# A change to a kernel

A Trainium2 kernel in raw Bass. Each change is traced through the code before it is run; then its result is given, and at the end why.

## The inputs

From the reference program:

~~~python
kernel_name = 'mk_decoder_preln_d2_seqx_r8_0beab3'
~~~

The reference program's inputs, by name, type and shape:

~~~text
x: float32 [4, 256, 256]
ctx_2048: float32 [4, 256, 256]
L0_attn_weight_qkv: float32 [384, 256]
L0_attn_weight_proj: float32 [256, 256]
L0_ffn_w1: float32 [1024, 256]
L0_ffn_w2: float32 [256, 1024]
L1_attn_W_dq: float32 [256, 64]
L1_attn_W_uq: float32 [64, 256]
L1_attn_q_ln_g: float32 [64]
L1_attn_q_ln_b: float32 [64]
L1_attn_W_dkv: float32 [256, 64]
L1_attn_W_ukv: float32 [64, 512]
L1_attn_kv_ln_g: float32 [64]
L1_attn_kv_ln_b: float32 [64]
L1_attn_W_o: float32 [256, 256]
L1_xattn_Wq: float32 [256, 256]
L1_xattn_bq: float32 [256]
L1_xattn_Wkv: float32 [256, 512]
L1_xattn_bkv: float32 [512]
L1_xattn_Wp: float32 [256, 256]
L1_xattn_bp: float32 [256]
L1_ffn_w_cls: float32 [64, 256]
L1_ffn_bias: float32 [64]
L1_ffn_w_gate_up: float32 [32, 256, 256]
L1_ffn_w_down: float32 [32, 128, 256]
~~~

## The kernel

This version passes the check below. Parts that the changes do not touch are left out, as marked.

~~~python
import concourse.bass as bass
from concourse import mybir
from contextlib import ExitStack
F32 = mybir.dt.float32
BF16 = mybir.dt.bfloat16
I16 = mybir.dt.int16
F16 = mybir.dt.float16
U32 = mybir.dt.uint32
ALU = mybir.AluOpType
ACT = mybir.ActivationFunctionType
AX = mybir.AxisListType
P = 128
NB, SEQ, D = 4, 256, 256
NT = NB * SEQ // P
KD = D // P
H, HD = 16, 16
FF = 1024
KF = FF // P
LOW = 64
# ... lines 20 to 33 left out
ROUND = 12582912.0
# ... lines 35 to 40 left out
def decoder_kernel(nc, x_in, ctx_in, ctxT_in, wqkvT_in, wprojT_in, w1T_in, w2T_in, wdq_in, wuq_in, qg_in, qb_in,
# ... lines 42 to 44 left out
    with es:
# ... lines 46 to 51 left out
        ps = es.enter_context(nc.psum_tensor("ps", [P, 8, 512], F32))
        X = sb("X", [P, NT, D])
        XN = sb("XN", [P, NT, D])
        XT = sb("XT", [P, KD, NT * P])
        AT = sb("AT", [P, NT, D])
# ... lines 57 to 61 left out
        roundc = sb("roundc", [P, 2])
        identf = sb("identf", [P, P])
# ... lines 64 to 80 left out
        wuv = sb("wuv", [P, D])
        lng = sb("lng", [P, 1])
        lnb = sb("lnb", [P, 1])
# ... lines 84 to 92 left out
        A = sb("A", [P, 16384])
# ... lines 94 to 99 left out
        V4 = A[:, 8192:12288].rearrange("p (t h c) -> p t h c", t=NT, h=H)
# ... lines 101 to 105 left out
        MM4 = AT[:, 0:4, :].rearrange("p t c -> p (t c)").rearrange("p (t c) -> p t c", t=NT)
        CN = A[:, 15360:16384].rearrange("p (t c) -> p t c", t=NT)
        CNT = XN[:, 0:4, :].rearrange("p t c -> p (t c)")
# ... lines 109 to 143 left out
        QXT = A[:, 4096:4352].bitcast(BF16).rearrange("p (s k c) -> p s k c", s=2, k=KD)
# ... lines 145 to 154 left out
        KV = sb("KV", [P, NT, 2 * D])
        kmax = sb("kmax", [P, NT, H])
        sk = sb("sk", [P, NT, H])
        rk = sb("rk", [P, NT, H])
        kpart_flat = sb("kpart", [P, NT * H * 4 * HD], BF16)
        kpart = kpart_flat[:, :].rearrange("p (t h a d) -> p t h a d", t=NT, h=H, a=4)
        kpart_rows = kpart_flat[:, :].rearrange("p (t c) -> p t c", t=NT)
        ktmp = sb("ktmp", [P, 2, D])
# ... lines 163 to 168 stand in the diff
        sq5 = sb("sq5", [P, NT, H])
        rq5 = sb("rq5", [P, NT, H])
        kv_flat = KV[:, :, :].rearrange("p t c -> p (t c)")
# ... lines 172 to 199 left out
        VL6 = onehot6[:, 6144:8192].rearrange("p (n t e c) -> p n t e c", n=4, t=NT, e=EG)
        slot_token = sb("slot_token", [P, NE], U32)
# ... lines 202 to 208 stand in the diff
            low_psum lstats_ready laggr_ready lrstd_ready cn_ready cnT_psum cnT_ready upq_psum upk_psum upq_ready upk_ready v4_psum v4_ready
            s4_psum max4_ready m4T_psum qm4_ready s4T_psum exp4_ready mask4_ready o4_psum oq4_ready norm4_step on4_ready
# ... lines 211 to 214 left out
        S = {n: sem(n) for n in names}
# ... lines 216 to 223 left out
        G4 = NB * 4
# ... lines 225 to 227 left out
        def bank4(kind, u):
            return 2 + SLOTS4.index((kind, u)) % 2
        def wait_bank4(eng, kind, u):
            i = SLOTS4.index((kind, u))
# ... lines 232 to 238 left out
        def ln(kind, t):
            return LN_ORDER.index((kind, t)) + 1
# ... lines 241 to 246 stand in the diff
            done, ahead = q >= 1, q + 2 < NT
            SIDE5 += [("at", q - 1)] * done + [("wo", q + 2)] * ahead + [("wp", q - 1)] * done + [("x4", q + 2)] * ahead
            SIDE5 += [("q5", q + 2)] * ahead + [("x5", q - 1)] * done + [("lg", q - 1)] * done
        SIDE_READ = {"at": "at5T_ready", "wp": "xp_ready", "wo": "xo_ready", "x5": "x5T_ready", "x4": "x4T_ready", "lg": "lg_ready", "q5": "uq5_ready"}
        def wait_side_read(eng, i):
            if 0 <= i < len(SIDE5):
                kind, t = SIDE5[i]
                eng.wait_ge(S[SIDE_READ[kind]], t + 1)
        def ye_count(e):
            return e + 1 + sum(c <= e for c in COMBINE)
        def wait_scattered(eng, e):
            j = SCATTER.index(e)
# ... lines 259 to 264 left out
        def score_products(eng, e, j, done, queries=range(4), keys=None):
            for iq in queries:
                eng.wait_ge(S["qkv_ready"], 2 * iq + j + 1)
                for ik in keys or range(iq + 1):
                    q = qkv_heads(2 * iq + j, 0, 64).rearrange("p g (r d) -> p g r d", d=HD)
                    k = qkv_heads(2 * ik + j, 64, HD).unsqueeze(2).to_broadcast([P, 4, 4, HD])
# ... lines 271 to 281 left out
        def _(sp):
# ... lines 283 to 291 left out
            sp.dma_start(wdown2[:, :, 0:LOW], wdq_in.rearrange("(k p) c -> p k c", p=P)).then_inc(S["low_loaded"], 16)
            sp.dma_start(wdown2[:, :, LOW:2 * LOW], wdkv_in.rearrange("(k p) c -> p k c", p=P)).then_inc(S["low_loaded"], 16)
            sp.wait_ge(S["pads_ready"], 4)
            sp.dma_start(wupq[0:LOW, :, :, 0:HD].rearrange("p g r c -> p (g r) c"), wuq_in.rearrange("l (h c) -> l h c", c=HD)).then_inc(S["low_loaded"], 16)
            sp.dma_start(wupk[LOW:P, :, :, 0:HD].rearrange("p g r c -> p (g r) c"), wukv_in[:, 0:D].rearrange("l (h c) -> l h c", c=HD)).then_inc(S["low_loaded"], 16)
            sp.dma_start(wuv[LOW:P, :], wukv_in[:, D:2 * D]).then_inc(S["low_loaded"], 16)
            for dst, src in ((lng[0:LOW, :], qg_in), (lng[LOW:P, :], kvg_in), (lnb[0:LOW, :], qb_in), (lnb[LOW:P, :], kvb_in)):
                sp.dma_start(dst, src.rearrange("(p a) -> p a", a=1)).then_inc(S["low_loaded"], 16)
            for r in range(4):
                sp.dma_start(woT4[32 * r:32 * r + HD, :, :], woT_in.rearrange("(g r d) c -> r d g c", g=4, r=4)[r]).then_inc(S["w_loaded"], 16)
            for dst, src in ((wq5, wq_in), (wp5, wp_in), (wclsT, wclsT_in)):
                sp.dma_start(dst[:, :, :], src.rearrange("(k p) c -> p k c", p=P)).then_inc(S["w_loaded"], 16)
            for dst, src in ((bqr, bq_in), (bpr, bp_in), (rbias, rbias_in)):
                sp.dma_start(dst[:, :], row(src)).then_inc(S["w_loaded"], 16)
            sp.wait_ge(S["pads_ready"], 5)
# ... lines 307 to 313 left out
                sp.dma_start(WD[:, e % WS, :], wdown_in[e, :, :]).then_inc(wg_loaded[e % 4], 16)
# ... lines 315 to 321 stand in the diff
                if t >= 2:
# ... lines 323 to 363 left out
        def _(pool):
# ... lines 365 to 389 left out
            for pad in (wupq[:, :, :, :], wupk[:, :, :, :], wuv[:, :], woT4[:, :, :]):
                g.memset(pad, 0.0).then_inc(S["pads_ready"], 1)
# ... lines 392 to 399 left out
            g.memset(zeros[:, :], 0.0).then_inc(S["pads_ready"], 1)
            g.memset(kpart[:, :, :, 3, :].rearrange("p t h d -> p (t h) d"), 0.0).then_inc(S["pads_ready"], 1)
# ... lines 402 to 407 left out
            for iq in (1, 2):
                off = iq * (iq + 1) // 2
                for ik in range(1, iq + 1):
                    pool.wait_ge(S["prod1_ready"], done)
                    first = prod[1][:, off, :] if ik == 1 else AT[:, 2 * iq + 1, :]
# ... lines 413 to 448 stand in the diff
                g.tensor_scalar(ve4[:, 2 * s:2 * s + 2], mv4[:, 2 * s:2 * s + 2, 1], EPS, None, ALU.add).then_inc(S["rstd_e"], 1)
                pool.wait_ge(S["rstd_e"], 8 + s + 1)
                g.tensor_tensor(rs4[:, 2 * s:2 * s + 2], ve4[:, 2 * s:2 * s + 2], neghalf[:, 0:2], ALU.pow).then_inc(S["lrstd_ready"], 1)
# ... lines 452 to 460 stand in the diff
                first = ln(kind, lo)
# ... lines 462 to 465 left out
            def ln_apply(kind, t):
                pool.wait_ge(S["rstd_ready"], 8 + ln(kind, t))
                g.tensor_scalar(XN[:, t, :], X[:, t, :], mv[:, t, 0:1], rstd[:, t:t + 1], ALU.subtract, ALU.mult).then_inc(S["xn_ready"], 1)
            def add_bp(t):
                pool.wait_ge(S["xn_ready"], 4 * NT + ln("q", t))
                g.tensor_tensor(X[:, t, :], X[:, t, :], bpr[:, :], ALU.add).then_inc(S["xbias_ready"], 1)
# ... lines 472 to 480 left out
            for q in range(NT + 1):
# ... lines 482 to 492 left out
                if q >= 1:
                    ln_rstd("r", q - 1, q)
                    if q < NT:
# ... lines 496 to 510 stand in the diff
            def gather(e):
# ... lines 512 to 518 left out
            def scatter(e):
                j = SCATTER.index(e)
# ... lines 521 to 535 left out
        def _(act):
# ... lines 537 to 540 left out
            for s in range(NT + 1):
                if s < NT:
                    copy_T(0, s, s)
                if s >= 1:
                    act.wait_ge(S["qkv_psum"], s)
                    a.activation(qkv[:, s - 1, :], ps[:, 2 + (s - 1) % 2, 0:384], ACT.Copy).then_inc(S["qkv_ready"], 1)
            def copy_kv(t):
                act.wait_ge(S["kv_psum"], t + 1)
                a.activation(KV[:, t, :], ps[:, 4 + t % 2, :], ACT.Copy).then_inc(S["kv_copied"], 1)
            for t in range(NT - 2):
                copy_kv(t)
                if t == 2:
                    act.wait_ge(S["step1"], SUB_READY)
                    a.activation(SC[:, :, :, :], SC[:, :, :, :], ACT.Exp, scale=0.25).then_inc(S["exp1_ready"], 1)
            act.wait_ge(S["wscale_ready"], 2)
            w_flat = [w1stage.rearrange("p k c -> p (k c)"), w2stage.rearrange("p k c -> p (k c)")]
            for w in range(2):
                a.activation(w_flat[w], w_flat[w], ACT.Identity, scale=wrec[:, w:w + 1], bias=roundc[:, 0:1]).then_inc(S["wq_step"], 1)
# ... lines 559 to 562 left out
            for w in range(2):
                act.wait_ge(S["wq_step"], w + 1)
                a.activation(w_flat[w], w_flat[w], ACT.Identity, bias=roundc[:, 1:2]).then_inc(S["wq_step"], 1)
            for i in range(NB):
                act.wait_ge(S["bias2_ready"], i + 1)
                if i >= 2:
                    act.wait_ge(S["out2_psum"], i - 1)
# ... lines 570 to 575 stand in the diff
                    act.wait_ge(S["qxT_psum"], s + 1)
                    a.activation(QXT[:, s % 2, :, :], ps[:, s % 2, 0:P].bitcast(BF16).rearrange("p (k c) -> p k c", k=KD), ACT.Copy).then_inc(S["qxT_ready"], 1)
                if 1 <= s <= NT:
# ... lines 579 to 582 left out
                    a.activation(G3[:, u % 2, :], ps[:, 2 + 2 * (u % 2):4 + 2 * (u % 2), :], ACT.Gelu_apprx_tanh,
                                 scale=dq3[:, u:u + 1]).then_inc(S["gelu_ready"], 1)
                if s >= 2:
                    u = s - 2
                    act.wait_ge(S["qhT_psum"], u + 1)
                    a.activation(QHT[:, u % 2, :, :], ps[:, 6, :].bitcast(BF16).rearrange("p (k c) -> p k c", k=KF), ACT.Copy).then_inc(S["qhT_ready"], 1)
# ... lines 589 to 607 stand in the diff
            def side_copy(slot, bank, lo, done):
                a.activation(XTs[:, slot, :, :], ps[:, bank, lo:lo + D].rearrange("p (k c) -> p k c", k=KD), ACT.Copy).then_inc(S[done], 1)
            for n in range(2 * G4):
# ... lines 611 to 614 left out
                a.activation(E4[n // 2 % 3][:, 2 * (n % 2):2 * (n % 2) + 2, :], ps[:, bank:bank + 2, 0:384], ACT.Exp, scale=0.25).then_inc(S["exp4_ready"], 1)
# ... lines 616 to 619 left out
            for n in range(U5 + LAG5 + H):
# ... lines 621 to 635 left out
                if at_unit(n, Q5_H) is not None and q + 2 < NT:
                    act.wait_ge(S["q5_psum"], q + 3)
                    a.activation(AT[:, q + 2, :], ps[:, bank, 0:D], ACT.Copy).then_inc(S["uq5_ready"], 1)
# ... lines 639 to 642 left out
                if at_unit(n, LG_H) is not None and q >= 1:
                    act.wait_ge(S["lg_psum"], q)
                    a.activation(LG5[:, q - 1, :], ps[:, bank, D:D + NROUTE], ACT.Copy).then_inc(S["lg_ready"], 1)
                if n < U5:
# ... lines 647 to 653 stand in the diff
                                 bias=b5[:, n % 4:n % 4 + 1], accum_out=sum5[:, n:n + 1]).then_inc(S["exp5_ready"], 1)
            route_exp(EARLY, NT, STEPS_B)
            a.activation(table[:, 2:3], neghalf[:, 0:1], ACT.Silu)
            for s in range(NE + 2):
                if s < NE:
# ... lines 659 to 661 left out
                    a.activation(XET[:, s % 2, :, :], ps[:, 0, 0:D].rearrange("p (k c) -> p k c", k=KD), ACT.Copy).then_inc(S["xeT_ready"], 1)
# ... lines 663 to 668 left out
                if s >= 2:
# ... lines 670 to 674 left out
                    if e >= 4 and e - 4 in COMBINE:
                        act.wait_ge(S["part_step"], 4 * COMBINE.index(e - 4) + 2)
                    a.activation(YE[:, e % 4, :], ps[:, 2, 0:D], ACT.Copy, scale=weight).then_inc(S["ye_ready"], 1)
# ... lines 678 to 683 left out
        def _(pe):
            T = nc.tensor
            pe.wait_ge(S["const_ready"], 17)
            def keep_warm(bank, count):
                for _ in range(count):
                    T.matmul(ps[:, bank, :], identb[:, :], identb[:, :].unsqueeze(1).to_broadcast([P, 4, P]), start=True, stop=True)
# ... lines 690 to 756 left out
            for s in range(NT + 2):
                if s < NT:
# ... lines 759 to 767 left out
                    elif s == 0:
                        pe.wait_ge(S["x_ready"], 2 * NT)
                    for n in range(2):
                        for k in range(KD):
                            last = T.matmul(ps[:, 2 + 2 * (s % 2) + n, :], QXT[:, s % 2, k, :], w1t[:, k, n * 512:(n + 1) * 512], start=(k == 0), stop=(k == KD - 1))
                    last.then_inc(S["h3_psum"], 1)
                if s >= 2:
                    u = s - 2
                    if s >= NT - 2:
                        keep_warm((s + 1) % 2, 5)
# ... lines 778 to 785 left out
                        pe.wait_ge(S["x_ready"], 2 * NT + u)
                    for k in range(KF):
# ... lines 788 to 794 stand in the diff
            keep_warm(0, 6)
            pe.wait_ge(S["low_loaded"], 16 * 9)
            for s in range(NT + 1):
                if s < NT:
# ... lines 799 to 831 stand in the diff
            def heads4(buf, g, b, lo, hi):
# ... lines 833 to 835 left out
            pe.wait_ge(S["v4_ready"], NT)
            pe.wait_ge(S["pads_ready"], 8)
            pe.wait_ge(S["vrow_ready"], 1)
            for i in range(G4):
# ... lines 840 to 844 left out
                for r in range(4):
                    T.matmul(ps[:, base + r, SEQ:2 * SEQ], identb[:, :], causal[:, :].unsqueeze(1).to_broadcast([P, 2, P]), start=True, stop=True)
# ... lines 847 to 851 left out
            for b in range(NB):
                pe.wait_ge(S["max4_ready"], 2 * (G4 - 1) if b < NB - 1 else 2 * G4)
                for t in range(2):
                    last = T.transpose(ps[:, b, t * P:(t + 1) * P], MM4[:, 2 * b + t, :], identf[:, :])
# ... lines 856 to 871 left out
            for i in range(G4 + 2):
# ... lines 873 to 884 left out
                if i >= 2:
# ... lines 886 to 895 left out
                    for r in range(4):
                        last = T.matmul(ps[32 * r:32 * r + 32, bank, P:SEQ], V4[:, 2 * b + 1, 4 * g + r, :], e[:, r, 0:P], start=False, stop=True)
# ... lines 898 to 913 left out
            def early_positions():
                pe.wait_ge(S["router_ready"], 1)
                T.matmul(ps[:, 3, 0:EARLY * NE], lower[:, :], mr6[:, 0:EARLY, :].rearrange("p t e -> p (t e)"), start=True, stop=False)
                for t in range(EARLY - 1):
                    later = EARLY - 1 - t
                    T.matmul(ps[:, 3, (t + 1) * NE:EARLY * NE], onesb[:, :], mr6[:, t:t + 1, :].to_broadcast([P, later, NE]), start=False, stop=(t == EARLY - 2))
                for t in range(EARLY):
# ... lines 921 to 927 stand in the diff
                if n < U5:
                    h, q = n % H, n // H
# ... lines 930 to 939 left out
                if LAG5 <= n < U5 + LAG5:
# ... lines 941 to 946 left out
                    for k in range(8):
                        done = T.matmul(ps[:, 6 + q % 2, h * HD:(h + 1) * HD], PT5h[:, m % YB, k, :], VI[:, k, h * HD:(h + 1) * HD], start=(k == 0), stop=(k == 7))
# ... lines 949 to 1064 left out
        def _(dve):
# ... lines 1066 to 1130 left out
            for j, rows in ((0, (1, 2, 3)), (1, (3,))):
                for iq in rows:
                    off = iq * (iq + 1) // 2
                    dve.wait_ge(S[f"prod{j}_ready"], (8, 12)[j] + off + iq + 1)
                    v.tensor_reduce(AT[:, 2 * iq + j, :], prod[j][:, off:off + iq + 1, :].rearrange("p s c -> p c s"),
                                    AX.X, ALU.add).then_inc(S["at_ready"], 1)
# ... lines 1137 to 1142 left out
            for s in range(NB + 2):
                if s < NB:
                    dve.wait_ge(S["s2_psum"], s + 1)
                    v.tensor_reduce(nm2[:, s % 2, :], ps[:, 2 + s % 2, :].rearrange("p (e c) -> p e c", e=2), AX.X, ALU.max, negate=True).then_inc(S["nm2_ready"], 1)
                    dve.wait_ge(S["nm2_ready"], s + 1)
                    v.tensor_scalar(b2[:, s % 2, :], nm2[:, s % 2, :], 1.0 / 16, None, ALU.mult).then_inc(S["bias2_ready"], 1)
                if 1 <= s <= NB:
                    i = s - 1
                    dve.wait_ge(S["exp2_ready"], 2 * (i + 1))
                    v.reciprocal(r2[:, i % 2, :], sum2[:, i % 2, :]).then_inc(S["r2_ready"], 1)
# ... lines 1153 to 1155 left out
                if s < 2:
                    dve.wait_ge(S["wq_step"], s + 3)
                    stage, dst = ((w1stage, w1t), (w2stage, w2t))[s]
# ... lines 1159 to 1171 stand in the diff
                    for j in range(2):
                        norm_stats(2, 2 * i + j, NT)
# ... lines 1174 to 1176 left out
            v.tensor_reduce(am3[:, :], XN[:, :, :], AX.X, ALU.max, apply_absolute_value=True).then_inc(S["dq3_step"], 1)
# ... lines 1178 to 1180 left out
            v.reciprocal(qs3[:, :], am3[:, :]).then_inc(S["dq3_step"], 1)
# ... lines 1182 to 1185 left out
            for s in range(NT + 1):
                if s < NT:
                    v.tensor_scalar(XN[:, s, :], XN[:, s, :], qs3[:, s:s + 1], ROUND, ALU.mult, ALU.add).then_inc(S["qx_step"], 1)
                if s >= 1:
                    dve.wait_ge(S["qx_step"], s)
                    v.tensor_scalar(QX[:, s - 1, :], XN[:, s - 1, :], -ROUND, None, ALU.add).then_inc(S["qx_ready"], 1)
            for s in range(NT + 1):
                if s < NT:
                    dve.wait_ge(S["gelu_ready"], s + 1)
                    g3 = G3[:, s % 2, :]
                    v.tensor_reduce(am3b[:, s:s + 1], g3, AX.X, ALU.max, apply_absolute_value=True).then_inc(S["am3_step"], 1)
# ... lines 1197 to 1199 left out
                    v.reciprocal(qs3b[:, s:s + 1], am3b[:, s:s + 1]).then_inc(S["am3_step"], 1)
# ... lines 1201 to 1204 left out
                    v.tensor_scalar(g3, g3, qs3b[:, s:s + 1], ROUND, ALU.mult, ALU.add).then_inc(S["qh_step"], 1)
                    dve.wait_ge(S["qh_step"], 2 * s + 1)
                    if s >= 2:
                        dve.wait_ge(S["qhT_psum"], s - 1)
                    v.tensor_scalar(QH[:, s % 2, :], g3, -ROUND, None, ALU.add).then_inc(S["qh_step"], 1)
                    dve.wait_ge(S["qh_step"], 2 * s + 2)
# ... lines 1211 to 1216 stand in the diff
                    v.scalar_tensor_tensor(X[:, u, :], ps[:, 7, 0:D], dq3b[:, u:u + 1], X[:, u, :], ALU.mult, ALU.add).then_inc(S["x_ready"], 1)
                if s >= 2:
                    norm_stats(3, s - 2, 2 * NT)
# ... lines 1220 to 1233 stand in the diff
                    for k in range(2):
                        v.bn_stats(st4[:, 2 * s + k, :], ps[:, 2 + s % 4, k * LOW:(k + 1) * LOW]).then_inc(S["lstats_ready"], 1)
# ... lines 1236 to 1241 stand in the diff
                        c = 2 * (s - 1) + k
# ... lines 1243 to 1252 stand in the diff
                sc = ps[:, 4 * (i % 2):4 * (i % 2) + 4, :]
                dve.wait_ge(S["s4_psum"], i + 1)
                for t, (lo, hi) in enumerate(((P + SEQ, 2 * SEQ), (P, P + SEQ))):
                    v.tensor_reduce(MM4[:, 2 * b + t, :].rearrange("p (r c) -> p r c", r=4)[:, :, HD + g], sc[:, :, lo:hi], AX.X, ALU.max, negate=True).then_inc(S["max4_ready"], 1)
            for b in range(NB):
                dve.wait_ge(S["m4T_psum"], b + 1)
                q = QT4[:, :, b * SEQ:(b + 1) * SEQ]
                v.tensor_tensor(q, q, ps[:, b, 0:SEQ].unsqueeze(1).to_broadcast([P, 4, SEQ]), ALU.add).then_inc(S["qm4_ready"], 1)
            def side_residual(t, bank, lo, psum, done):
                dve.wait_ge(S[psum], t + 1)
                v.tensor_tensor(X[:, t, :], X[:, t, :], ps[:, bank, lo:lo + D], ALU.add).then_inc(S[done], 1)
            def side_stats(kind, t, done, count):
                dve.wait_ge(S[done], count)
                v.bn_stats(stats[:, t, :], X[:, t, :]).then_inc(S["stats_ready"], 1)
                dve.wait_ge(S["stats_ready"], 4 * NT + ln(kind, t))
                v.bn_aggr(mv[:, t, :], stats[:, t, :]).then_inc(S["aggr_ready"], 1)
            def side_norm(kind, t):
                dve.wait_ge(S["rstd_ready"], 8 + ln(kind, t))
                v.tensor_scalar(XN[:, t, :], X[:, t, :], mv[:, t, 0:1], rstd[:, t:t + 1], ALU.subtract, ALU.mult).then_inc(S["xn_ready"], 1)
# ... lines 1272 to 1274 left out
            def query_scales(lo, hi, first):
                dve.wait_ge(S["uq5_ready"], hi)
                heads = AT[:, lo:hi, :].rearrange("p t (h d) -> p (t h) d", d=HD)
# ... lines 1278 to 1286 left out
            for u in range(G4):
# ... lines 1288 to 1300 left out
                        v.tensor_scalar(wp5[:, k, :], wp5[:, k, :], svrv[:, 0, k:k + 1], INT_AS_F16, ALU.mult, ALU.mult).then_inc(S["vscale_ready"], 1)
# ... lines 1302 to 1316 left out
                if u == 9:
# ... lines 1318 to 1323 left out
                    heads = AT[:, 0:2, :].rearrange("p t (h d) -> p (t h) d", d=HD)
# ... lines 1325 to 1362 left out
            def route_weights(lo, hi):
                total, zero, scale = s6[:, 2, lo:hi], s6[:, 3, lo:hi], s6[:, 4, lo:hi]
# ... lines 1365 to 1387 left out
            def list_diagonal(n):
                dve.wait_ge(S["grid_psum"], n + 1)
                grid = ps[:, 3, 256 + n * 64:320 + n * 64].rearrange("p (e c) -> p e c", e=EG)
                v.tensor_tensor(diag6[:, n % 2, :, :], grid, same6[:, :].unsqueeze(2).to_broadcast([P, EG, 8]), ALU.mult).then_inc(S["diag_ready"], 1)
            def tokens(n):
                dve.wait_ge(S["list_psum"], n + 1)
                found = ps[:, 3, n * 64:(n + 1) * 64].rearrange("p (e c) -> p e c", e=EG)
                v.tensor_tensor(pick6[:, n % 2, :, :], found, low6[:, :].unsqueeze(1).to_broadcast([P, EG, 8]), ALU.mult).then_inc(S["list_step"], 1)
                dve.wait_ge(S["list_step"], 3 * n + 3)
                v.tensor_reduce(list6[:, n % 2, :], pick6[:, n % 2, :, :], AX.X, ALU.add).then_inc(S["list_step"], 1)
# ... lines 1398 to 1400 left out
            for n in range(U5 + LAG5 + H):
                if n < U5:
                    h, q = n % H, n // H
                    dve.wait_ge(S["s5_psum"], n + 1)
                    v.tensor_reduce(nm5[:, n % 4:n % 4 + 1], ps[:, 2 * (n % 3):2 * (n % 3) + 2, :].rearrange("p a c -> p (a c)"), AX.X, ALU.max, negate=True).then_inc(S["max5_ready"], 1)
                    dve.wait_ge(S["max5_ready"], n + 1)
# ... lines 1407 to 1413 stand in the diff
                if n == U5:
# ... lines 1415 to 1419 left out
                if at_unit(n, 0) is not None and q >= 1:
                    dve.wait_ge(S["p5V_done"], q * H)
                    v.reciprocal(r5[:, :], sum5[:, (q - 1) * H:q * H]).then_inc(S["r5_ready"], 1)
                    dve.wait_ge(S["r5_ready"], q)
                    v.tensor_tensor(AT[:, q - 1, :].rearrange("p (h d) -> p h d", d=HD), ps[:, bank, 0:D].rearrange("p (h d) -> p h d", d=HD),
                                    r5[:, :].unsqueeze(2).to_broadcast([P, H, HD]), ALU.mult).then_inc(S["o5_ready"], 1)
# ... lines 1426 to 1519 left out
~~~

## The check

Each version is built for the chip and then run in the instruction-level simulator with its race detector on. The run must end, and the outputs must be finite and agree with the reference within bounds. A version can fail by a data race, a semaphore race, a deadlock, NaN or inf, wrong values, a read of memory that it has not written, or a refusal by the build. The simulator fills memory that was never written with NaN and refuses most reads of bytes that still belong to an earlier tile. The race detector takes semaphore waits and drains, with what follows from them, as order. Queue order serves between TensorE's matmuls and transposes, except in the row-tile case below; on another engine it does not order a compute instruction's write after an earlier compute instruction's read, whatever the distance. It also counts as data races, when nothing orders them, two engines on one PSUM bank and 32-partition quadrant, reads included; two matmuls from different row tiles of one tiling mode into one bank and quadrant; and two Pool instructions in which different Q7 cores both read or both write the same 16 partitions, the cores being counted from each operand's start partition. A wait on an engine's compute instruction covers its earlier compute instructions. Most reads of SBUF or PSUM bytes last written under another tensor's name are refused, padding included.

## Change 1, to the kernel above

~~~diff
--- before.py
+++ after.py
@@ -163,6 +163,7 @@
         vmax = sb("vmax", [P, D])
         vm2 = sb("vm2", [P, KD])
         svrv = sb("svrv", [P, 2, KD])
+        VABS = XT[:, :, :].rearrange("p k c -> p (k c)").rearrange("p (t c) -> p t c", t=NT)
         svb = AT[:, 4:6, :].rearrange("p t (a c) -> p (t a) c", a=2)
         svrow = AT[:, 6:8, :].rearrange("p t (a c) -> p (t a) c", a=2)
         VI = sb("VI", [P, NT, D], F16)
@@ -202,7 +203,7 @@
         names = """x_loaded w0_loaded ctx_loaded w_loaded w1_loaded w2_loaded low_loaded rows_ready
             const_ready pads_ready rstd_e rstd_ready stats_ready aggr_ready xn_ready x_ready tp_psum tp_ready
             qkv_psum qkv_ready prod0_ready prod1_ready step1 exp1_ready at_ready proj_psum
-            kv_psum kv_copied kscale_ready kq_step vmax_ready vstat_psum vscale_ready vrow_ready vint_ready
+            kv_psum kv_copied vabs_ready kscale_ready quant_step vmax_ready vstat_psum vscale_ready vrow_ready quant_round
             wabs_ready wtot_psum wscale_ready wq_step w_ternary
             s2_psum nm2_ready bias2_ready exp2_ready r2_ready attn2_ready out2_psum
             dq3_step qx_step qx_ready qxT_psum qxT_ready h3_psum gelu_ready am3_step qh_step qh_ready qhT_psum qhT_ready out3_psum
@@ -241,6 +242,18 @@
         def at_unit(n, h):
             q, rest = (n - LAG5) // H, (n - LAG5) % H
             return q if n >= LAG5 and rest == h else None
+        STEP_ORDER = [("v", t) for t in range(NT)] + [("k", t) for t in range(NT)]
+        for s in range(NT + 2):
+            STEP_ORDER += [(kind, s - i) for i, kind in enumerate(("scale", "rest", "last")) if 0 <= s - i < NT]
+        ROUND_ORDER = []
+        for s in range(NT + 1):
+            ROUND_ORDER += [("v_up", s)] * (s < NT) + [("v_int", s - 1)] * (s >= 1)
+        for s in range(NT + 3):
+            ROUND_ORDER += [(kind, s - i) for kind, i in (("k_up", 0), ("part0", 1), ("k_int", 0), ("part1", 2), ("part2", 3)) if 0 <= s - i < NT]
+        def stepped(kind, t):
+            return STEP_ORDER.index((kind, t)) + 1
+        def rounded(kind, t):
+            return ROUND_ORDER.index((kind, t)) + 1
         AT_H, WO_H, WP_H, X4_H, Q5_H, X5_H, LG_H = 2, 4, 6, 8, 10, 12, 14
         SIDE5 = []
         for q in range(NT + 1):
@@ -315,7 +328,7 @@
             sp.wait_ge(S["out3_psum"], NT)
             sp.wait_ge(S["pads_ready"], 6)
             for t in range(NT):
-                sp.wait_ge(S["kq_step"], 8 * (t + 1))
+                sp.wait_ge(S["quant_round"], rounded("part2", t))
                 sp.dma_start_transpose(KT5[:, :, t * P:(t + 1) * P], kpart_rows[:, t, :]).then_inc(S["k5T_loaded"], 16)
             def query_T(t):
                 sp.wait_ge(S["q5i_ready"], t + 1)
@@ -413,36 +426,12 @@
                     g.tensor_tensor(AT[:, 2 * iq + 1, :], first, prod[1][:, off + ik, :], ALU.add).then_inc(S["prod1_ready"], 1)
                     done += 1
             norm_rstd(1)
-            pool.wait_ge(S["tp_psum"], 2 * NT)
-            g.memset(MM4[:, :, :], 0.0).then_inc(S["pads_ready"], 1)
             pool.wait_ge(S["w_ternary"], 2)
             g.memset(V4[:, :, :, HD:HD + 1], 1.0).then_inc(S["pads_ready"], 1)
             g.memset(V4[:, :, :, HD + 1:2 * HD], 0.0).then_inc(S["pads_ready"], 1)
+            pool.wait_ge(S["tp_psum"], 2 * NT)
+            g.memset(MM4[:, :, :], 0.0).then_inc(S["pads_ready"], 1)
             norm_rstd(2)
-            for t in range(NT):
-                c = 8 * t
-                kt = KV[:, t, 0:D].rearrange("p (h d) -> p h d", h=H)
-                a = ktmp[:, 0, :].rearrange("p (h d) -> p h d", h=H)
-                b = ktmp[:, 1, :].rearrange("p (h d) -> p h d", h=H)
-                if t == 0:
-                    pool.wait_ge(S["kscale_ready"], 3)
-                if t > 0:
-                    pool.wait_ge(S["kq_step"], c)
-                g.tensor_tensor(a, kt, rk[:, t, :].unsqueeze(2).to_broadcast([P, H, HD]), ALU.mult).then_inc(S["kq_step"], 1)
-                pool.wait_ge(S["kq_step"], c + 1)
-                g.tensor_scalar(b, a, ROUND, -ROUND, ALU.add, ALU.add).then_inc(S["kq_step"], 1)
-                pool.wait_ge(S["kq_step"], c + 2)
-                g.tensor_tensor(a, b, sk[:, t, :].unsqueeze(2).to_broadcast([P, H, HD]), ALU.mult).then_inc(S["kq_step"], 1)
-                pool.wait_ge(S["kq_step"], c + 3)
-                g.tensor_copy(kpart[:, t, :, 0, :], a).then_inc(S["kq_step"], 1)
-                pool.wait_ge(S["kq_step"], c + 4)
-                g.tensor_tensor(b, a, kpart[:, t, :, 0, :], ALU.subtract).then_inc(S["kq_step"], 1)
-                pool.wait_ge(S["kq_step"], c + 5)
-                g.tensor_copy(kpart[:, t, :, 1, :], b).then_inc(S["kq_step"], 1)
-                pool.wait_ge(S["kq_step"], c + 6)
-                g.tensor_tensor(a, b, kpart[:, t, :, 1, :], ALU.subtract).then_inc(S["kq_step"], 1)
-                pool.wait_ge(S["kq_step"], c + 7)
-                g.tensor_copy(kpart[:, t, :, 2, :], a).then_inc(S["kq_step"], 1)
             norm_rstd(3)
             for s in range(NT):
                 pool.wait_ge(S["laggr_ready"], 2 * (s + 1))
@@ -452,9 +441,22 @@
             pool.wait_ge(S["vrow_ready"], 1)
             rv = svrow[:, 2:4, :].rearrange("p k c -> p (k c)")
             for t in range(NT):
-                g.tensor_tensor(KV[:, t, D:2 * D], KV[:, t, D:2 * D], rv, ALU.mult).then_inc(S["vint_ready"], 1)
-                pool.wait_ge(S["vint_ready"], 2 * t + 1)
-                g.tensor_scalar(VI[:, t, :], KV[:, t, D:2 * D], ROUND, -ROUND, ALU.add, ALU.add).then_inc(S["vint_ready"], 1)
+                g.tensor_tensor(KV[:, t, D:2 * D], KV[:, t, D:2 * D], rv, ALU.mult).then_inc(S["quant_step"], 1)
+            pool.wait_ge(S["kscale_ready"], 3)
+            for t in range(NT):
+                kt = KV[:, t, 0:D].rearrange("p (h d) -> p h d", h=H)
+                g.tensor_tensor(kt, kt, rk[:, t, :].unsqueeze(2).to_broadcast([P, H, HD]), ALU.mult).then_inc(S["quant_step"], 1)
+            for s in range(NT + 2):
+                if s < NT:
+                    kt = KV[:, s, 0:D].rearrange("p (h d) -> p h d", h=H)
+                    pool.wait_ge(S["quant_round"], rounded("k_int", s))
+                    g.tensor_tensor(kt, kt, sk[:, s, :].unsqueeze(2).to_broadcast([P, H, HD]), ALU.mult).then_inc(S["quant_step"], 1)
+                for i in (1, 2):
+                    t = s - i
+                    if 0 <= t < NT:
+                        kt = KV[:, t, 0:D].rearrange("p (h d) -> p h d", h=H)
+                        pool.wait_ge(S["quant_round"], rounded(f"part{i - 1}", t))
+                        g.tensor_tensor(kt, kt, kpart[:, t, :, i - 1, :], ALU.subtract).then_inc(S["quant_step"], 1)
             pool.wait_ge(S["out2_psum"], NB)
             g.memset(ctx_sb[:, :, :], 0.0).then_inc(S["pads_ready"], 1)
             def ln_rstd(kind, lo, hi):
@@ -496,15 +498,15 @@
                         ln_apply("r", q - 1)
                 if q + 2 < NT:
                     t = q + 2
-                    c = 8 * NT + 3 * q
+                    c = 5 * NT + 3 * q
                     pool.wait_ge(S["q5_step"], 5 + 3 * (q + 1))
-                    g.tensor_scalar(sq5[:, t, :], sq5[:, t, :], 0.25, None, ALU.mult).then_inc(S["kq_step"], 1)
+                    g.tensor_scalar(sq5[:, t, :], sq5[:, t, :], 0.25, None, ALU.mult).then_inc(S["quant_step"], 1)
                     heads = AT[:, t, :].rearrange("p (h d) -> p h d", d=HD)
                     scaled = ktmp[:, 0, :].rearrange("p (h d) -> p h d", d=HD)
-                    g.tensor_tensor(scaled, heads, rq5[:, t, :].unsqueeze(2).to_broadcast([P, H, HD]), ALU.mult).then_inc(S["kq_step"], 1)
-                    pool.wait_ge(S["kq_step"], c + 2)
-                    g.tensor_scalar(kpart[:, t, :, 0, :], scaled, ROUND, -ROUND, ALU.add, ALU.add).then_inc(S["kq_step"], 1)
-                    pool.wait_ge(S["kq_step"], c + 3)
+                    g.tensor_tensor(scaled, heads, rq5[:, t, :].unsqueeze(2).to_broadcast([P, H, HD]), ALU.mult).then_inc(S["quant_step"], 1)
+                    pool.wait_ge(S["quant_step"], c + 2)
+                    g.tensor_scalar(kpart[:, t, :, 0, :], scaled, ROUND, -ROUND, ALU.add, ALU.add).then_inc(S["quant_step"], 1)
+                    pool.wait_ge(S["quant_step"], c + 3)
                     g.tensor_copy(kpart[:, t, :, 1:3, :], kpart[:, t, :, 0:1, :].to_broadcast([P, H, 2, HD])).then_inc(S["q5i_ready"], 1)
             pool.wait_ge(S["s5_psum"], U5)
             g.iota(token6, pattern=[[1, DUMP]], base=0, channel_multiplier=0, allow_small_or_imprecise_dtypes=True).then_inc(S["const6_ready"], 1)
@@ -570,6 +572,7 @@
                 for e in range(2):
                     a.activation(E2[:, i % 2, e, :], ps[:, 2 + i % 2, e * D:(e + 1) * D], ACT.Exp, scale=1.0 / 16, bias=b2[:, i % 2, e:e + 1],
                                  accum_out=sum2[:, i % 2, e:e + 1]).then_inc(S["exp2_ready"], 1)
+            a.activation(VABS[:, :, :], KV[:, :, D:2 * D], ACT.Abs).then_inc(S["vabs_ready"], 1)
             a.activation(table[:, 0:1], neghalf[:, 0:1], ACT.Gelu_apprx_tanh)
             for s in range(NT + 2):
                 if s < NT:
@@ -589,19 +592,47 @@
             a.activation(table[:, 1:2], neghalf[:, 0:1], ACT.Exp)
             for s in range(NT):
                 copy_T(2, s, s)
-            act.wait_ge(S["vstat_psum"], 2)
-            a.activation(svrow[:, :, :], ps[:, 7, :].rearrange("p (a c) -> p a c", a=4), ACT.Copy).then_inc(S["vrow_ready"], 1)
-            for s in range(NT + 2):
-                if s < NT:
-                    act.wait_ge(S["cnT_psum"], s + 1)
-                    a.activation(CNT[:, s * P:(s + 1) * P], ps[:, s % 2, 0:P], ACT.Identity, scale=lng[:, 0:1], bias=lnb[:, 0:1]).then_inc(S["cnT_ready"], 1)
+            def values4_out(t):
+                act.wait_ge(S["v4_psum"], t + 1)
+                a.activation(V4[:, t, :, 0:HD], ps[:, 6 + t % 2, 0:D].rearrange("p (h c) -> p h c", h=H), ACT.Copy).then_inc(S["v4_ready"], 1)
+            for s in range(NT):
+                act.wait_ge(S["cnT_psum"], s + 1)
+                a.activation(CNT[:, s * P:(s + 1) * P], ps[:, s % 2, 0:P], ACT.Identity, scale=lng[:, 0:1], bias=lnb[:, 0:1]).then_inc(S["cnT_ready"], 1)
                 if s >= 2:
-                    t = s - 2
-                    act.wait_ge(S["v4_psum"], t + 1)
-                    a.activation(V4[:, t, :, 0:HD], ps[:, 6 + t % 2, 0:D].rearrange("p (h c) -> p h c", h=H), ACT.Copy).then_inc(S["v4_ready"], 1)
+                    values4_out(s - 2)
             for j in range(8):
+                if j == 2:
+                    values4_out(NT - 2)
+                    values4_out(NT - 1)
+                if j == 3:
+                    act.wait_ge(S["vstat_psum"], 2)
+                    a.activation(svrow[:, :, :], ps[:, 0, :].rearrange("p (a c) -> p a c", a=4), ACT.Copy).then_inc(S["vrow_ready"], 1)
                 act.wait_ge(S["upq_psum"], j + 1)
                 a.activation(QT4[:, j % 4, (j // 4) * 512:(j // 4 + 1) * 512], ps[:, 2 + 2 * (j % 3), :], ACT.Copy).then_inc(S["upq_ready"], 1)
+            def round_up(t, rows, source):
+                act.wait_ge(S["quant_step"], stepped(source, t))
+                a.activation(rows, rows, ACT.Identity, bias=roundc[:, 0:1]).then_inc(S["quant_round"], 1)
+            def round_down(kind, t, dst, rows):
+                act.wait_ge(S["quant_round"], rounded(kind, t))
+                a.activation(dst, rows, ACT.Identity, bias=roundc[:, 1:2]).then_inc(S["quant_round"], 1)
+            def cast_part(i, t):
+                act.wait_ge(S["quant_step"], stepped(("scale", "rest", "last")[i], t))
+                a.activation(kpart[:, t, :, i, :], KV[:, t, 0:D].rearrange("p (h d) -> p h d", h=H), ACT.Copy).then_inc(S["quant_round"], 1)
+            for s in range(NT + 1):
+                if s < NT:
+                    round_up(s, KV[:, s, D:2 * D], "v")
+                if s >= 1:
+                    round_down("v_up", s - 1, VI[:, s - 1, :], KV[:, s - 1, D:2 * D])
+            for s in range(NT + 3):
+                if s < NT:
+                    round_up(s, KV[:, s, 0:D], "k")
+                if 0 <= s - 1 < NT:
+                    cast_part(0, s - 1)
+                if s < NT:
+                    round_down("k_up", s, KV[:, s, 0:D], KV[:, s, 0:D])
+                for i in (1, 2):
+                    if 0 <= s - i - 1 < NT:
+                        cast_part(i, s - i - 1)
             def route_exp(lo, hi, count):
                 act.wait_ge(S["step6"], count)
                 a.activation(L6[:, lo:hi, :], L6[:, lo:hi, :], ACT.Exp).then_inc(S["exp6_ready"], 1)
@@ -647,7 +678,7 @@
                     h, q = n % H, n // H
                     act.wait_ge(S["bias5_ready"], n + 1)
                     if h == 0 and q >= 2:
-                        act.wait_ge(S["kq_step"], 8 * NT + 3 * (q - 2) + 1)
+                        act.wait_ge(S["quant_step"], 5 * NT + 3 * (q - 2) + 1)
                     if n >= YB:
                         act.wait_ge(p5T_loaded[n % YB], 16 * (n // YB))
                     a.activation(Y5[:, n % YB, :], ps[:, 2 * (n % 3):2 * (n % 3) + 2, :], ACT.Exp, scale=sq5[:, q, h:h + 1],
@@ -788,7 +819,7 @@
                         last = T.matmul(ps[:, 7, 0:D], QHT[:, u % 2, k, :], w2t[:, k, :], start=(k == 0), stop=(k == KF - 1))
                     last.then_inc(S["out3_psum"], 1)
             keep_warm(0, 4)
-            pe.wait_ge(S["vmax_ready"], 1)
+            pe.wait_ge(S["vmax_ready"], 3)
             for k in range(KD):
                 last = T.transpose(ps[:, 6, k * P:(k + 1) * P], vmax[:, k * P:(k + 1) * P], identf[:, :])
             last.then_inc(S["vstat_psum"], 1)
@@ -799,33 +830,40 @@
                     to_T(2, s, XN[:, s, :], S["xn_ready"], 3 * NT + s + 1)
                 if s >= 1:
                     project(2, s - 1, s - 1, 2 + (s - 1) % 4, wdown2, 2 * LOW, S["low_psum"], S["cn_ready"], 2 * (s - 4))
-            pe.wait_ge(S["vscale_ready"], 4)
-            for a in range(2):
-                for k in range(KD):
-                    last = T.matmul(ps[:, 7, (a * KD + k) * P:(a * KD + k + 1) * P], svb[:, a * KD + k, :], identf[:, :], start=True, stop=True)
-            last.then_inc(S["vstat_psum"], 1)
-            for s in range(NT + 2):
-                if s < NT:
-                    pe.wait_ge(S["cn_ready"], 2 * (s + 1))
-                    if s >= 2:
-                        pe.wait_ge(S["cnT_ready"], s - 1)
-                    T.transpose(ps[:, s % 2, 0:P], CN[:, s, :], identf[:, :]).then_inc(S["cnT_psum"], 1)
+            def values4(t):
+                pe.wait_ge(S["cnT_ready"], t + 1)
+                if t == 0:
+                    pe.wait_ge(S["vscale_ready"], 1)
+                if t >= 2:
+                    pe.wait_ge(S["v4_ready"], t - 1)
+                T.matmul(ps[:, 6 + t % 2, 0:D], CNT[LOW:P, t * P:(t + 1) * P], wuv[LOW:P, :], start=True, stop=True).then_inc(S["v4_psum"], 1)
+            for s in range(NT):
                 if s >= 2:
-                    t = s - 2
-                    pe.wait_ge(S["cnT_ready"], t + 1)
-                    if t >= 2:
-                        pe.wait_ge(S["v4_ready"], t - 1)
-                    elif t == 1:
-                        pe.wait_ge(S["vrow_ready"], 1)
-                    T.matmul(ps[:, 6 + t % 2, 0:D], CNT[LOW:P, t * P:(t + 1) * P], wuv[LOW:P, :], start=True, stop=True).then_inc(S["v4_psum"], 1)
+                    pe.wait_ge(S["cnT_ready"], s - 1)
+                keep_warm(s % 2, 1)
+                pe.wait_ge(S["cn_ready"], 2 * (s + 1))
+                T.transpose(ps[:, s % 2, 0:P], CN[:, s, :], identf[:, :]).then_inc(S["cnT_psum"], 1)
+                if s >= 2:
+                    values4(s - 2)
             for j in range(8):
                 half, g = j // 4, j % 4
                 cols = slice(half * 512, (half + 1) * 512)
+                if j == 2:
+                    values4(NT - 2)
+                    values4(NT - 1)
+                    pe.wait_ge(S["vscale_ready"], 4)
+                    for a in range(2):
+                        for k in range(KD):
+                            last = T.matmul(ps[:, 0, (a * KD + k) * P:(a * KD + k + 1) * P], svb[:, a * KD + k, :], identf[:, :], start=True, stop=True)
+                    last.then_inc(S["vstat_psum"], 1)
+                    pe.wait_ge(S["v4_ready"], NT)
+                if j == 0:
+                    pe.wait_ge(S["cnT_ready"], NT // 2)
+                if j == 4:
+                    pe.wait_ge(S["cnT_ready"], NT)
                 if j >= 3:
                     pe.wait_ge(S["upq_ready"], j - 2)
                     pe.wait_ge(S["upk_ready"], j - 2)
-                if j == 2:
-                    pe.wait_ge(S["v4_ready"], NT)
                 bank = 2 + 2 * (j % 3)
                 T.matmul(ps[:, bank, :], wupq[0:LOW, g, :, :].rearrange("p r c -> p (r c)"), CNT[0:LOW, cols], start=True, stop=True).then_inc(S["upq_psum"], 1)
                 T.matmul(ps[:, bank + 1, :], wupk[LOW:P, g, :, :].rearrange("p r c -> p (r c)"), CNT[LOW:P, cols], start=True, stop=True).then_inc(S["upk_psum"], 1)
@@ -921,7 +959,7 @@
                     last = T.matmul(ps[:, 3, EARLY * NE:NT * NE], onesb[:, :], mr6[:, t:t + 1, :].to_broadcast([P, NT - EARLY, NE]), start=(t == 0), stop=False)
                 last.then_inc(S["pos6_psum"], 1)
             pe.wait_ge(S["k5T_loaded"], 16 * NT)
-            pe.wait_ge(S["vint_ready"], 2 * NT)
+            pe.wait_ge(S["quant_round"], rounded("v_int", NT - 1))
             side = 0
             for n in range(U5 + LAG5 + H):
                 before = side
@@ -1159,13 +1197,6 @@
                     v.tensor_scalar(dst[:, :, :], stage, 1.0, -1.0, ALU.min, ALU.max).then_inc(S["w_ternary"], 1)
                 if s >= 2:
                     i = s - 2
-                    if i == NB - 1:
-                        dve.wait_ge(S["kv_copied"], NT)
-                        v.tensor_reduce(kmax[:, :, :], KV[:, :, 0:D].rearrange("p t (h d) -> p t h d", h=H), AX.X, ALU.max, apply_absolute_value=True).then_inc(S["kscale_ready"], 1)
-                        dve.wait_ge(S["kscale_ready"], 1)
-                        v.tensor_scalar(sk[:, :, :], kmax[:, :, :], 1.0 / 127, 1e-8, ALU.mult, ALU.max).then_inc(S["kscale_ready"], 1)
-                        dve.wait_ge(S["kscale_ready"], 2)
-                        v.reciprocal(rk[:, :, :], sk[:, :, :]).then_inc(S["kscale_ready"], 1)
                     dve.wait_ge(S["out2_psum"], i + 1)
                     for j in range(2):
                         v.tensor_tensor(X[:, 2 * i + j, :], X[:, 2 * i + j, :], ps[:, 4 + i % 2, j * D:(j + 1) * D], ALU.add).then_inc(S["x_ready"], 1)
@@ -1211,6 +1242,10 @@
                     dve.sem_inc(S["qh_ready"], 1)
                 if s == NT:
                     v.tensor_reduce(vmax[:, :], KV[:, :, D:2 * D].rearrange("p t c -> p c t"), AX.X, ALU.max, apply_absolute_value=True).then_inc(S["vmax_ready"], 1)
+                if s == NT:
+                    for w in (4, 2, 1):
+                        dve.wait_ge(*{4: (S["vabs_ready"], 1), 2: (S["vmax_ready"], 1), 1: (S["vmax_ready"], 2)}[w])
+                        v.tensor_tensor(VABS[:, 0:w, :] if w > 1 else vmax[:, :].unsqueeze(1), VABS[:, 0:w, :], VABS[:, w:2 * w, :], ALU.max).then_inc(S["vmax_ready"], 1)
                 if s >= 1:
                     u = s - 1
                     dve.wait_ge(S["out3_psum"], u + 1)
@@ -1220,14 +1255,6 @@
             norm_stats(3, NT - 1, 2 * NT)
             norm_stats(3, NT, 2 * NT)
             norm(3)
-            dve.wait_ge(S["vstat_psum"], 1)
-            v.tensor_reduce(vm2[:, :], ps[:, 6, 0:D].rearrange("p (k c) -> p k c", k=KD), AX.X, ALU.max).then_inc(S["vscale_ready"], 1)
-            dve.wait_ge(S["vscale_ready"], 1)
-            v.tensor_scalar(svrv[:, 0, :], vm2[:, :], 1.0 / 127, 1e-8, ALU.mult, ALU.max).then_inc(S["vscale_ready"], 1)
-            dve.wait_ge(S["vscale_ready"], 2)
-            v.reciprocal(svrv[:, 1, :], svrv[:, 0, :]).then_inc(S["vscale_ready"], 1)
-            dve.wait_ge(S["vscale_ready"], 3)
-            v.tensor_copy(svb[:, :, :], svrv[:, :, :].rearrange("p a k -> p (a k)").unsqueeze(2).to_broadcast([P, 4, P])).then_inc(S["vscale_ready"], 1)
             for s in range(NT + 1):
                 if s < NT:
                     dve.wait_ge(S["low_psum"], s + 1)
@@ -1236,6 +1263,16 @@
                     for k in range(2):
                         dve.wait_ge(S["lstats_ready"], 2 * s + k + 1)
                         v.bn_aggr(mv4[:, 2 * s + k, :], st4[:, 2 * s + k, :]).then_inc(S["laggr_ready"], 1)
+                if s == 1:
+                    dve.wait_ge(S["vstat_psum"], 1)
+                    v.tensor_reduce(vm2[:, :], ps[:, 6, 0:D].rearrange("p (k c) -> p k c", k=KD), AX.X, ALU.max).then_inc(S["vscale_ready"], 1)
+                    dve.wait_ge(S["vscale_ready"], 1)
+                    v.tensor_scalar(svrv[:, 0, :], vm2[:, :], 1.0 / 127, 1e-8, ALU.mult, ALU.max).then_inc(S["vscale_ready"], 1)
+                    dve.wait_ge(S["vscale_ready"], 2)
+                    v.reciprocal(svrv[:, 1, :], svrv[:, 0, :]).then_inc(S["vscale_ready"], 1)
+                if s == NT:
+                    dve.wait_ge(S["vscale_ready"], 3)
+                    v.tensor_copy(svb[:, :, :], svrv[:, :, :].rearrange("p a k -> p (a k)").unsqueeze(2).to_broadcast([P, 4, P])).then_inc(S["vscale_ready"], 1)
                 if s >= 1:
                     dve.wait_ge(S["lrstd_ready"], s)
                     for k in range(2):
@@ -1243,10 +1280,16 @@
                         v.tensor_scalar(CN[:, s - 1, k * LOW:(k + 1) * LOW], ps[:, 2 + (s - 1) % 4, k * LOW:(k + 1) * LOW], mv4[:, c, 0:1], rs4[:, c:c + 1],
                                         ALU.subtract, ALU.mult).then_inc(S["cn_ready"], 1)
             v.tensor_reduce(kone[:, :], identf[:, :].rearrange("p (r c) -> p c r", r=4)[:, HD:HD + 4, :], AX.X, ALU.add).then_inc(S["const6_ready"], 1)
+            dve.wait_ge(S["kv_copied"], NT)
+            v.tensor_reduce(kmax[:, :, :], KV[:, :, 0:D].rearrange("p t (h d) -> p t h d", h=H), AX.X, ALU.max, apply_absolute_value=True).then_inc(S["kscale_ready"], 1)
             dve.wait_ge(S["const6_ready"], 5)
             for j in range(8):
                 dve.wait_ge(S["upk_psum"], j + 1)
                 v.tensor_scalar(KT4[:, j % 4, (j // 4) * 512:(j // 4 + 1) * 512], ps[:, 3 + 2 * (j % 3), :], kone[:, j % 4:j % 4 + 1], None, ALU.add).then_inc(S["upk_ready"], 1)
+            dve.wait_ge(S["kscale_ready"], 1)
+            v.tensor_scalar(sk[:, :, :], kmax[:, :, :], 1.0 / 127, 1e-8, ALU.mult, ALU.max).then_inc(S["kscale_ready"], 1)
+            dve.wait_ge(S["kscale_ready"], 2)
+            v.reciprocal(rk[:, :, :], sk[:, :, :]).then_inc(S["kscale_ready"], 1)
             dve.wait_ge(S["pads_ready"], 9)
             for i in range(G4):
                 b, g = i // 4, i % 4
@@ -1407,7 +1450,7 @@
                     if n >= 4:
                         dve.wait_ge(S["exp5_ready"], n - 3)
                     if h == 0 and q >= 2:
-                        dve.wait_ge(S["kq_step"], 8 * NT + 3 * (q - 2) + 1)
+                        dve.wait_ge(S["quant_step"], 5 * NT + 3 * (q - 2) + 1)
                     v.tensor_scalar(b5[:, n % 4:n % 4 + 1], nm5[:, n % 4:n % 4 + 1], sq5[:, q, h:h + 1], LN255, ALU.mult, ALU.add).then_inc(S["bias5_ready"], 1)
                 q = (n - LAG5) // H
                 bank = 6 + (q + 1) % 2
~~~

### Trace

1. The hunks, in order.
- `VABS`: a [128, 8, 256] view of all of `XT`.
- Names: `vabs_ready`, `quant_step`, `quant_round` replace `kq_step`, `vint_ready`.
- `STEP_ORDER` (40 entries), `ROUND_ORDER` (16 + 40 entries), `stepped`, `rounded`.
- SP: the `kpart` transposes wait on `rounded("part2", t)`.
- Pool: the `MM4` memset moves behind the two `V4` memsets; the K quantise loop goes.
- Pool: in-place V and K multiplies and subtracts on `KV`, counting `quant_step`.
- Pool: query counts start at `5 * NT`.
- ACT: Abs of the V half of `KV` into `VABS`.
- ACT: `values4_out`; the `svrow` copy reads bank 0 at j == 3; rounding and casts.
- ACT and DVE: `sq5` waits on `quant_step`.
- PE: `vmax_ready` wait 1 becomes 3.
- PE: `values4`, `keep_warm(s % 2, 1)`, `svb` matmuls into bank 0 at j == 2.
- PE: `VI` wait on `rounded("v_int", 7)`.
- DVE: the `kmax`/`sk`/`rk` block moves later.
- DVE: a max tree over `VABS` is added behind the `vmax` reduce.
- DVE: the `vm2`/`svrv`/`svb` block moves into the low-rank loop.

2. Increments of `vmax_ready`, all on DVE at s == NT. The context line `v.tensor_reduce(vmax[:, :], KV[:, :, D:2 * D]...).then_inc(S["vmax_ready"], 1)` is kept and gives 1. The tree adds three more:
- w = 4: waits `vabs_ready` ≥ 1, writes `VABS[:, 0:4]`, gives 2.
- w = 2: waits `vmax_ready` ≥ 1, reads `VABS[:, 0:2]` and `VABS[:, 2:4]`, writes `VABS[:, 0:2]`, gives 3.
- w = 1: waits `vmax_ready` ≥ 2, reads `VABS[:, 0:1]` and `VABS[:, 1:2]`, writes `vmax`, gives 4.
The constants 1, 2, 3 fit a count of three increments; with the kept reduce there are four, so each wait is one short.

3. Does w = 2 wait for the w = 4 write? Its wait of 1 is met by the old reduce, which precedes w = 4. It then reads `VABS[:, 0:4]`, written by the instruction directly before it. The Trainium skill, "VectorE: DVE Perf Modes", states that the flush after a Vector op does not make a same-engine read after a write safe: with no semaphore between two consecutive ops the tail of the tile was read stale. No wait on count 2 stands between them. The access is unordered on every schedule.

4. Does w = 1 wait for w = 2? Its wait of 2 is met by w = 4. It reads `VABS[:, 0:2]`, which w = 2 writes under count 3. A second unordered read after write. Its write of `vmax` against the old reduce's write is ordered, since count 2 covers count 1.

5. Does PE wait for the last write of `vmax`? `pe.wait_ge(S["vmax_ready"], 3)` passes once w = 2 completes. The transposes read `vmax[:, k * P:(k + 1) * P]` while w = 1, count 4, may still be writing it. No later DVE count is awaited between that wait and the transposes. PE's earlier waits are partly left out; DVE's s == NT trip is followed by the `x_ready` increment for u = 7, and PE's printed wait `2 * NT + u` at u = 7 is 23, met by the s = 7 trip, before the tree. This is a cross-engine race of read against write. All increments come from one engine in order, so the meeting increment is unique: not a semaphore race.

6. The Abs, which runs earlier. It reads `KV[:, :, D:2 * D]`, written by ACT's own `copy_kv`, with no `kv_copied` wait of its own. The nearest waits are `bias2_ready` ≤ 4 and `out2_psum` ≤ 2. The removed DVE wait on `kv_copied` stood after those, so it never covered this point. The copies for t = 6, 7 are not in the printed loop (`range(NT - 2)`) and probably stand in lines 559 to 562, left out; `wq_step` waits on ACT's own instructions follow, 3 and 4 reaching ACT through DVE's `bias2_ready`. DVE waits `wq_step` 4 at s = 1 before `bias2_ready` 3, which covers all earlier ACT instructions. That closes it if the copies precede line 563.

7. The Abs writes all of `XT`. Are PE's reads of `XT` done? The scores `s2_psum` 4 are known through `bias2_ready` 4. Whether the `out2` matmuls for i = 2, 3 read `XT` is decided in lines left out. The name stays `XT`, and the Abs writes it whole before the tree reads it. Later `copy_T(2, s, s)` may write `XT` after the tree; its waits are left out.

8. The kept reduce reads `KV`, and DVE's `kv_copied` wait before it was removed. DVE's `gelu_ready` waits cover ACT's earlier copies, which closes it.

9. `STEP_ORDER` against Pool: v 1–8, k 9–16; s = 0 scale 0 (17); s = 1 scale 1, rest 0; s = 9 last 7 (40 = `5 * NT`). Pool issues scale, i = 1, i = 2 in that order. They agree. `ROUND_ORDER` against ACT: k_up s, part0 s−1, k_int s, part1 s−2, part2 s−3, as issued. Cycle? Pool at s waits k_int s, part0 s−1, part1 s−2, all in ACT's trip s, which needs only Pool's trip s−1. No cycle.

10. Pool's in-place writes to `KV`. V: `vrow_ready` follows `vstat_psum` 2, `vscale_ready` 4, after the DVE reduce of V. K: `kscale_ready` 3 covers the `kmax` read. Subtracts wait on the cast that read `kt`. These close on those waits.

11. `pads_ready`: 7 and 8 are now the `V4` memsets, 9 the `MM4` one. PE waits 8 and DVE waits 9 before writing `MM4`; both fit the new order.

12. PE banks. `keep_warm(s % 2, 1)` at s ≥ 2 follows `cnT_ready` s−1, the reader of that bank. At s = 0, 1 the bank's last reader is ACT's copy, ordered through `project` waits that are left out. Bank 6 at t = 0 waits `vscale_ready` 1. Bank 0 at j == 2: `values4(7)` waits `cnT_ready` 8. The next writer of bank 0 waits `vrow_ready` 1. Bank 6/7 reuse at j == 2 waits `v4_ready` 8, which ACT gives at its j == 2 after `upq_psum` 2. DVE writes `svb` at s == NT after `low_psum` 8; PE reaches j == 2 after `cn_ready` 16. No deadlock there.

13. Operands: Abs, Identity with a pointer bias into fp16 `VI`, bf16 casts in SBUF, and `vmax.unsqueeze(1)` as [128, 1, 256] match their inputs. No space is added.

14. Weighing. Steps 3 and 4 are unordered reads after writes on DVE on every schedule, met first at w = 2; step 5 adds a PE read against a DVE write of `vmax`. Both writers of `vmax` give the same values, so wrong numbers are not expected ahead of the detector. The run is forecast to stop on a data race on `VABS` or `vmax`.

Verdict before the run: it fails with a data race (chance of passing: 3 in 100).

### Result

The version failed with a data race.

~~~text
RaceCondition: Single-core race (core 0)
READ(XT) without proper synchronization with prior op WRITE(XT) which is DVE instruction #251, but this READ is only synchronized with DVE instructions through #250.
Prior Instruction I-6964 : DVE TensorTensor wait:S[vabs_ready]>=1 out=[dt.float32@XT_set:[[2048, 128], [1, 1024]]] in=[dt.float32@XT_set:[[2048, 128], [1, 1024]], dt.float32@XT_set+1024:[[2048, 128], [1, 1024]]] op=AluOpType.max  update:S[vmax_ready]++1
Current Instruction I-6966 : DVE TensorTensor wait:S[vmax_ready]>=1 out=[dt.float32@XT_set:[[2048, 128], [1, 512]]] in=[dt.float32@XT_set:[[2048, 128], [1, 512]], dt.float32@XT_set+512:[[2048, 128], [1, 512]]] op=AluOpType.max  update:S[vmax_ready]++1
~~~

## Trying a fix

Steps 2 and 3 found it: I-6964 (#251) is w = 4, I-6966 w = 2, whose `vmax_ready` >= 1 reaches only #250, the old reduce. That reduce must go: counts 1, 2, 3 then fit, mending step 4's wait and step 5's PE wait too.

~~~diff
--- before.py
+++ after.py
@@ -1242,6 +1242,4 @@
                     dve.sem_inc(S["qh_ready"], 1)
                 if s == NT:
-                    v.tensor_reduce(vmax[:, :], KV[:, :, D:2 * D].rearrange("p t c -> p c t"), AX.X, ALU.max, apply_absolute_value=True).then_inc(S["vmax_ready"], 1)
-                if s == NT:
                     for w in (4, 2, 1):
                         dve.wait_ge(*{4: (S["vabs_ready"], 1), 2: (S["vmax_ready"], 1), 1: (S["vmax_ready"], 2)}[w])
~~~

Without the reduce, w = 4 gives count 1, w = 2 waits 1 and gives 2, w = 1 waits 2 and gives 3, and PE's wait of 3 covers the only write of `vmax`. The tree still computes the same maximum from `VABS`. The risk left lies in lines left out: another reader of `vmax_ready`, or the `XT` ordering behind step 7. Both look unlikely, so a pass is expected. Chance of passing: 90 in 100.

The patched version passed the check.

The run confirms that the kept reduce was the fault: with it gone the check passes, the waits of 1, 2 and 3 standing as written. It does not prove each hunk alone, and the patched version was not run on a chip. The patch cures the fault: each wait now covers the write it needs, and no wait is added. Nothing of the change is given up. The reduce did not have to go, as the try says: raising the waits to 2 for w = 2, 3 for w = 1 and 4 for PE would also match the four printed increments, but would keep a reduce whose result w = 1 overwrites; that version was not run.

## Why change 1 failed

A counted wait orders a read behind the increments that it counts and what is ordered before them, not behind an instruction of the same engine that counts later. Queue order does not stand in on the Vector engine: the check's rules give it only to TensorE, and the Trainium skill, "VectorE: DVE Perf Modes", measured stale tail columns on trn2 when a `tensor_copy` read what the previous Vector op had just written. Before the change one increment met PE's one wait. This kernel on a chip: not run.

The trace in hindsight. The forecast before the run was right. Steps 2 and 3 decided it and hold. The further faults of steps 4 and 5 come from the same extra count; the run stopped before them, and the patched version has neither. Steps 6, 7 and 12 rested partly on left-out lines (the last `copy_kv` calls, reads of `XT`, the `project` waits); the patched version keeps those lines and passed, so the check has no objection there.

To carry over. When new instructions replace an old one on a counted semaphore, check that the old incrementing line is gone or counted, then number every increment in order and see that each wait's count covers the instruction that wrote the bytes being read, same-engine Vector waits included.
